# First raw-Bass version of the fused condition, ternary-FFN and residual kernel with hand-placed semaphores over five engines

A Trainium2 kernel in raw Bass, reviewed for correctness before it was run.

## The reference

~~~python
import numpy as np
import jax
import jax.numpy as jnp
def _softmax(x, axis=-1):
    return jax.nn.softmax(x, axis=axis)
def _gelu(x):
    return jax.nn.gelu(x, approximate=True)
def _silu(x):
    return jax.nn.silu(x)
def _sigmoid(x):
    return jax.nn.sigmoid(x)
def _layernorm(x, axis=-1, eps=1e-05):
    m = jnp.mean(x, axis=axis, keepdims=True)
    v = jnp.var(x, axis=axis, keepdims=True)
    return (x - m) / jnp.sqrt(v + eps)
def _scatter_add(tgt, idx, src, axis=0):
    return tgt.at[idx].add(src)
def _segment_sum(src, seg, n):
    return jax.ops.segment_sum(src, seg, n)
kernel_name = 'mk_adaln_ffn_d1_seqx_r8_3069ba'
def setup_inputs(seed: int=0):
    np.random.seed(seed)
    _w = jnp.asarray
    def _rec_inputs():
        import jax
        import jax.numpy as jnp
        _rk = jax.random.key(seed)
        x = -8.015e-05 + 0.9999 * jax.random.normal(jax.random.fold_in(_rk, 1), (32, 32, 256), jnp.float32)
        _lenS = 32 - jax.random.randint(jax.random.fold_in(_rk, 7), (32,), 0, max(1, 32 // 4) + 1, jnp.int32)
        _lenS2 = 32 - jax.random.randint(jax.random.fold_in(_rk, 8), (32,), 0, max(1, 32 // 4) + 1, jnp.int32)
        cond_1024 = 0.00191187 + 0.999416 * jax.random.normal(jax.random.fold_in(_rk, 11), (32, 128), jnp.float32)
        return (x, cond_1024)
    x, cond_1024 = _rec_inputs()
    def _L0_cond_setup():
        import jax, jax.numpy as jnp
        import numpy as np
        B, N, V_DIM, Q_DIM = (32, 100, 256, 128)
        key = jax.random.key(seed)
        k1, k2, k3, k4 = jax.random.split(key, 4)
        v = jax.random.normal(k1, (B, N, V_DIM), dtype=jnp.float32)
        q = jax.random.normal(k2, (B, Q_DIM), dtype=jnp.float32)
        W3 = jax.random.normal(k3, (Q_DIM, V_DIM), dtype=jnp.float32) * (1.0 / np.sqrt(Q_DIM))
        b3 = jnp.zeros((V_DIM,), dtype=jnp.float32)
        W2 = jax.random.normal(k4, (V_DIM, V_DIM), dtype=jnp.float32) * (1.0 / np.sqrt(V_DIM))
        b2 = jnp.zeros((V_DIM,), dtype=jnp.float32)
        return {'v': v, 'q': q, 'W3': W3, 'b3': b3, 'W2': W2, 'b2': b2}
    _L0_cond_all = _L0_cond_setup()
    _L0_cond_in = {k: v for k, v in _L0_cond_all.items() if k in ('W3', 'b3', 'W2', 'b2')}
    del _L0_cond_all
    def _L0_ffn_setup():
        import jax, jax.numpy as jnp
        import numpy as np
        D_MODEL = 256
        D_EXPERT = 1024
        EPS = 1e-08
        def ternary_quant(w):
            scale = jnp.mean(jnp.abs(w)) + EPS
            q = jnp.clip(jnp.round(w / scale), -1.0, 1.0) * scale
            return w + jax.lax.stop_gradient(q - w)
        key = jax.random.key(seed)
        k_x, k_up, k_gate, k_down = jax.random.split(key, 4)
        std_in = 1.0 / np.sqrt(D_MODEL)
        std_exp = 1.0 / np.sqrt(D_EXPERT)
        return {'x': jax.random.normal(k_x, (4, 256, D_MODEL), dtype=jnp.float32), 'W_up': jax.random.normal(k_up, (D_EXPERT, D_MODEL), dtype=jnp.float32) * std_in, 'W_gate': jax.random.normal(k_gate, (D_EXPERT, D_MODEL), dtype=jnp.float32) * std_in, 'W_down': jax.random.normal(k_down, (D_MODEL, D_EXPERT), dtype=jnp.float32) * std_exp}
    _L0_ffn_all = _L0_ffn_setup()
    _L0_ffn_in = {k: v for k, v in _L0_ffn_all.items() if k in ('W_up', 'W_gate', 'W_down')}
    del _L0_ffn_all
    return {'x': x, 'cond_1024': cond_1024, 'L0_cond_W3': _L0_cond_in['W3'], 'L0_cond_b3': _L0_cond_in['b3'], 'L0_cond_W2': _L0_cond_in['W2'], 'L0_cond_b2': _L0_cond_in['b2'], 'L0_ffn_W_up': _L0_ffn_in['W_up'], 'L0_ffn_W_gate': _L0_ffn_in['W_gate'], 'L0_ffn_W_down': _L0_ffn_in['W_down']}
def reference(x, cond_1024, L0_cond_W3, L0_cond_b3, L0_cond_W2, L0_cond_b2, L0_ffn_W_up, L0_ffn_W_gate, L0_ffn_W_down):
    import jax
    import jax.numpy as jnp
    def _L0_cond_ref(v, q, W3, b3, W2, b2):
        import jax, jax.numpy as jnp
        import numpy as np
        B, N, V_DIM, Q_DIM = (32, 100, 256, 128)
        q_emb = jax.nn.relu(q @ W3 + b3)
        n = v.shape[1]
        v_sum = jnp.sum(v, axis=1, keepdims=True)
        x = (n * v + v_sum) * q_emb[:, None, :]
        return jax.nn.relu(x @ W2 + b2)
    def _L0_ffn_ref(x, W_up, W_gate, W_down):
        import jax, jax.numpy as jnp
        import numpy as np
        D_MODEL = 256
        D_EXPERT = 1024
        EPS = 1e-08
        def ternary_quant(w):
            scale = jnp.mean(jnp.abs(w)) + EPS
            q = jnp.clip(jnp.round(w / scale), -1.0, 1.0) * scale
            return w + jax.lax.stop_gradient(q - w)
        wu = ternary_quant(W_up)
        wg = ternary_quant(W_gate)
        wd = ternary_quant(W_down)
        up = jnp.einsum('bsd,ed->bse', x, wu)
        gate = jnp.einsum('bsd,ed->bse', x, wg)
        hidden = jax.nn.silu(up) * gate
        return jnp.einsum('bse,de->bsd', hidden, wd)
    x = x + _L0_ffn_ref(_L0_cond_ref(x, cond_1024, L0_cond_W3, L0_cond_b3, L0_cond_W2, L0_cond_b2), L0_ffn_W_up, L0_ffn_W_gate, L0_ffn_W_down)
    return x
_drawn_inputs = setup_inputs
def setup_inputs(seed=0):
    import zlib
    import numpy as np
    out = dict(_drawn_inputs(seed))
    spreads = {'L0_cond_b3': (0.0, 0.1), 'L0_cond_b2': (0.0, 0.8)}
    factors = {}
    for name, (base, spread) in spreads.items():
        noise = np.random.default_rng([zlib.crc32(name.encode()), seed]).standard_normal(out[name].shape)
        drawn = base * np.exp(spread * noise) if base else spread * noise
        out[name] = jnp.asarray(drawn.astype(out[name].dtype))
    for name, factor in factors.items():
        out[name] = (out[name] * factor).astype(out[name].dtype)
    return out
~~~

## The kernel

A first version; none has passed the check yet.

The kernel computes the conditioning layer, the ternary-quantised gated FFN and the residual in one launch, with features on partitions and tokens on the free dimension. The weights become -1, 0 or 1 on chip, and their scales are applied later, at the SiLU, the gate product and the final add. Activations are split into a rounded float32r part and a float32r remainder, so fast matmuls keep near-fp32 accuracy. Per-stage semaphores let the DMAs, ScalarE, VectorE and TensorE overlap, and the eight PSUM banks are rotated by hand.

~~~python
import concourse.bass as bass
from concourse import mybir
from contextlib import ExitStack
def adaln_ffn_kernel(nc: bass.Bass, x_t: bass.AP, small: bass.AP, w2: bass.AP,
                     w_up: bass.AP, w_gate: bass.AP, w_down: bass.AP, out: bass.AP):
    f32, f32r, bf16 = mybir.dt.float32, mybir.dt.float32r, mybir.dt.bfloat16
    ALU, ACT, AX = mybir.AluOpType, mybir.ActivationFunctionType, mybir.AxisListType
    P = 128
    NB, NTOK = small.shape[1] - 2 * P - 4, 32
    NQ, DT, QT = x_t.shape[1:]
    BQ = QT // NTOK
    ET = w_up.shape[1]
    HT = 2 * QT
    STEPS = 2 * ET
    LAG = 3
    NW = ET * DT * P
    NCH = 4
    CT = ET // NCH
    COUNT = float(P * NW)
    EPS = 1e-8
    WB = 4
    UP, GATE, DOWN = range(3)
    w_dram = [w_up, w_gate, w_down]
    ctx = ExitStack()
    with ctx:
        def sb(name, shape, dt):
            return ctx.enter_context(nc.sbuf_tensor(name, shape, dt))
        def sem(name):
            return ctx.enter_context(nc.semaphore(name))
        sm = sb("sm", list(small.shape), f32)
        w3_sb = sm[:, 0:2 * P]
        cond_sb = sm[:, 2 * P:2 * P + NB]
        b3_sb = sm[:, 2 * P + NB:2 * P + NB + 2]
        b2_sb = sm[:, 2 * P + NB + 2:2 * P + NB + 4]
        w2_sb = sb("w2_sb", [P, DT, DT * P], f32)
        x_sb = sb("x_sb", [P, NQ, DT, QT], f32)
        w_sb = [sb(f"w_sb{m}", [P, ET, DT, P], f32) for m in range(3)]
        neg = sb("neg", [P, CT, DT, P], bf16)
        neg2 = sb("neg2", [P, CT, DT, P], bf16)
        tern = [sb(f"tern{m}", [P, ET, DT, P], f32r) for m in range(3)]
        junk = sb("junk", [P, CT, DT, P], bf16)
        ones = sb("ones", [P, P], f32)
        warm = sb("warm", [P, HT], bf16)
        abs_sum = sb("abs_sum", [P, 3, NCH], f32)
        thr = sb("thr", [P, 3, 2], f32)
        scale = sb("scale", [P, 3], f32)
        q_emb = sb("q_emb", [P, DT, NB], f32)
        v_sum = sb("v_sum", [P, DT, NB], f32)
        xc = sb("xc", [P, NQ, DT, QT], f32)
        h = sb("h", [P, DT, NQ, QT], f32)
        h_hi = sb("h_hi", [P, DT, NQ, QT], f32r)
        h_lo = sb("h_lo", [P, DT, NQ, QT], f32r)
        hid = sb("hid", [P, STEPS, HT], f32)
        hid_hi = sb("hid_hi", [P, STEPS, HT], f32r)
        hid_lo = sb("hid_lo", [P, STEPS, HT], f32r)
        y_sb = sb("y_sb", [P, NQ, DT, QT], f32)
        bank = [ctx.enter_context(nc.psum_tensor(f"bank{i}", [P, HT], f32)) for i in range(8)]
        Q_BANK, SUM_BANK, WARM_BANK = 6, 7, 5
        w2_bank = [[0, 1], [2, 3], [4, 5], [4, 5]]
        y_bank = [[4, 5], [6, 7]]
        s_small, s_w2, s_out = sem("s_small"), sem("s_w2"), sem("s_out")
        s_x = [sem(f"s_x{q}") for q in range(NQ)]
        s_w = [[sem(f"s_w{m}_{c}") for c in range(NCH)] for m in range(3)]
        s_const = sem("s_const")
        s_q = sem("s_q")
        s_qemb = sem("s_qemb")
        s_vsum = sem("s_vsum")
        s_xs = sem("s_xs")
        s_xc = sem("s_xc")
        s_hp = sem("s_hp")
        s_h = sem("s_h")
        s_hlo = sem("s_hlo")
        s_abs = sem("s_abs")
        s_sum = sem("s_sum")
        s_thr = sem("s_thr")
        s_neg = sem("s_neg")
        s_tern = sem("s_tern")
        s_up = sem("s_up")
        s_silu = sem("s_silu")
        s_gate = sem("s_gate")
        s_hid = sem("s_hid")
        s_hihi = sem("s_hihi")
        s_hilo = sem("s_hilo")
        s_y = sem("s_y")
        s_fin = sem("s_fin")
        block = ctx.enter_context(nc.Block())
        def chunk(t, c):
            return t[:, c * CT:(c + 1) * CT, :, :]
        def half(t, hf):
            return t[:, 2 * hf:2 * hf + 2, :, :]
        @block.sync
        def _(sp):
            sp.dma_start(sm[:], small).then_inc(s_small, 16)
            sp.dma_start(x_sb[:, 0], x_t[:, 0]).then_inc(s_x[0], 16)
            sp.dma_start(w2_sb[:], w2).then_inc(s_w2, 16)
            sp.dma_start(x_sb[:, 1], x_t[:, 1]).then_inc(s_x[1], 16)
            for c in range(NCH):
                sp.dma_start(chunk(w_sb[UP], c), chunk(w_up, c)).then_inc(s_w[UP][c], 16)
            for q in range(2, NQ):
                sp.dma_start(x_sb[:, q], x_t[:, q]).then_inc(s_x[q], 16)
            for m in (GATE, DOWN):
                for c in range(NCH):
                    sp.dma_start(chunk(w_sb[m], c), chunk(w_dram[m], c)).then_inc(s_w[m][c], 16)
            n = 0
            for hf in range(2):
                for d in range(DT):
                    n += 1
                    sp.wait_ge(s_fin, n)
                    sp.dma_start(half(out, hf)[:, :, d], half(y_sb, hf)[:, :, d]).then_inc(s_out, 16)
            sp.wait_ge(s_out, 16 * n)
        @block.gpsimd
        def _(pool):
            nc.gpsimd.memset(warm[:], 0.0)
            nc.gpsimd.memset(ones[:], 1.0).then_inc(s_const, 1)
        @block.scalar
        def _(act):
            def abs_chunks(m, cs):
                for c in cs:
                    act.wait_ge(s_w[m][c], 16)
                    nc.scalar.activation(junk[:], chunk(w_sb[m], c), ACT.Abs,
                                         accum_out=abs_sum[:, m, c:c + 1]).then_inc(s_abs, 1)
            def h_quarter(q):
                for d in range(DT):
                    act.wait_ge(s_hp, DT * q + d + 1)
                    ps = bank[w2_bank[q][d]][:, 0:QT]
                    nc.scalar.activation(h[:, d, q], ps, ACT.Relu, bias=b2_sb[:, d:d + 1])
                    nc.scalar.activation(h_hi[:, d, q], ps, ACT.Relu, bias=b2_sb[:, d:d + 1]).then_inc(s_h, 1)
            def silu(i):
                act.wait_ge(s_up, i + 1)
                nc.scalar.activation(hid[:, i], bank[i % WB][:, :], ACT.Silu,
                                     scale=scale[:, UP:UP + 1]).then_inc(s_silu, 1)
            act.wait_ge(s_small, 16)
            abs_chunks(UP, range(NCH))
            h_quarter(0)
            h_quarter(1)
            act.wait_ge(s_thr, 1)
            for i in range(4):
                silu(i)
            h_quarter(2)
            silu(4)
            silu(5)
            h_quarter(3)
            silu(6)
            silu(7)
            abs_chunks(GATE, range(NCH))
            for i in range(8, 12):
                silu(i)
            abs_chunks(DOWN, range(NCH))
            for i in range(12, STEPS):
                silu(i)
            for i in range(STEPS):
                act.wait_ge(s_hid, i + 1)
                nc.scalar.activation(hid_hi[:, i], hid[:, i], ACT.Copy).then_inc(s_hihi, 1)
        @block.vector
        def _(dve):
            def x_quarter(q):
                bs = slice(BQ * q, BQ * (q + 1))
                dve.wait_ge(s_x[q], 16)
                xv = x_sb[:, q].rearrange("p d (b n) -> p d b n", n=NTOK)
                nc.vector.tensor_reduce(v_sum[:, :, bs], xv, AX.X, ALU.add).then_inc(s_vsum, 1)
                dve.wait_ge(s_vsum, q + 1)
                for d in range(DT):
                    last = nc.vector.scalar_tensor_tensor(
                        out=xc[:, q, d].rearrange("p (b n) -> p b n", n=NTOK), in0=xv[:, d], scalar=float(NTOK),
                        in1=v_sum[:, d, bs].unsqueeze(2).to_broadcast([P, BQ, NTOK]), op0=ALU.mult, op1=ALU.add)
                last.then_inc(s_xs, 1)
                dve.wait_ge(s_xs, q + 1)
                nc.vector.tensor_tensor(
                    xc[:, q].rearrange("p d (b n) -> p d b n", n=NTOK),
                    xc[:, q].rearrange("p d (b n) -> p d b n", n=NTOK),
                    q_emb[:, :, bs].unsqueeze(3).to_broadcast([P, DT, BQ, NTOK]), ALU.mult).then_inc(s_xc, 1)
            def h_low(q):
                dve.wait_ge(s_h, DT * (q + 1))
                nc.vector.tensor_tensor(h_lo[:, :, q], h[:, :, q], h_hi[:, :, q].bitcast(f32),
                                        ALU.subtract).then_inc(s_hlo, 1)
            def thresholds(m):
                dve.wait_ge(s_sum, m + 1)
                ps = bank[SUM_BANK][:, 0:1]
                nc.vector.tensor_scalar(thr[:, m, 0:1], ps, 0.5 / COUNT, 0.5 * EPS, ALU.mult, ALU.add)
                nc.vector.tensor_scalar(thr[:, m, 1:2], ps, -0.5 / COUNT, -0.5 * EPS, ALU.mult, ALU.add)
                nc.vector.tensor_scalar(scale[:, m:m + 1], ps, 1.0 / COUNT, EPS, ALU.mult,
                                        ALU.add).then_inc(s_thr, 1)
                dve.wait_ge(s_thr, m + 1)
            def ternary(m):
                for c in range(NCH):
                    n = NCH * m + c
                    ng = (neg, neg2)[c % 2]
                    nc.vector.tensor_scalar(ng[:], chunk(w_sb[m], c), thr[:, m, 1:2], None,
                                            ALU.is_lt).then_inc(s_neg, 1)
                    dve.wait_ge(s_neg, n + 1)
                    nc.vector.scalar_tensor_tensor(
                        out=chunk(tern[m], c), in0=chunk(w_sb[m], c), scalar=thr[:, m, 0:1], in1=ng[:],
                        op0=ALU.is_gt, op1=ALU.subtract).then_inc(s_tern, 1)
            dve.wait_ge(s_q, 1)
            for d in range(DT):
                last = nc.vector.tensor_scalar(q_emb[:, d], bank[Q_BANK][:, NB * d:NB * (d + 1)],
                                               b3_sb[:, d:d + 1], 0.0, ALU.add, ALU.max)
            last.then_inc(s_qemb, 1)
            dve.wait_ge(s_qemb, 1)
            x_quarter(0)
            x_quarter(1)
            thresholds(UP)
            ternary(UP)
            h_low(0)
            h_low(1)
            x_quarter(2)
            x_quarter(3)
            h_low(2)
            h_low(3)
            thresholds(GATE)
            ternary(GATE)
            thresholds(DOWN)
            ternary(DOWN)
            def finish(hf):
                for d in range(DT):
                    dve.wait_ge(s_y, DT * hf + d + 1)
                    nc.vector.scalar_tensor_tensor(
                        out=half(y_sb, hf)[:, :, d],
                        in0=bank[y_bank[hf][d]][:, :].rearrange("p (q t) -> p q t", q=2),
                        scalar=scale[:, DOWN:DOWN + 1], in1=half(x_sb, hf)[:, :, d],
                        op0=ALU.mult, op1=ALU.add).then_inc(s_fin, 1)
            def hidden_low(i):
                dve.wait_ge(s_hihi, i + 1)
                nc.vector.tensor_tensor(hid_lo[:, i], hid[:, i], hid_hi[:, i].bitcast(f32),
                                        ALU.subtract).then_inc(s_hilo, 1)
            for i in range(STEPS):
                dve.wait_ge(s_gate, i + 1)
                dve.wait_ge(s_silu, i + 1)
                nc.vector.scalar_tensor_tensor(
                    out=hid[:, i], in0=bank[i % WB][:, :], scalar=scale[:, GATE:GATE + 1], in1=hid[:, i],
                    op0=ALU.mult, op1=ALU.mult).then_inc(s_hid, 1)
                if i:
                    hidden_low(i - 1)
                if i == ET + LAG:
                    finish(0)
            hidden_low(STEPS - 1)
            finish(1)
        @block.tensor
        def _(pe):
            def sum_matrix(m):
                pe.wait_ge(s_abs, NCH * (m + 1))
                if m:
                    pe.wait_ge(s_thr, m)
                for c in range(NCH):
                    last = nc.tensor.matmul(bank[SUM_BANK][:, 0:1], ones[:], abs_sum[:, m, c:c + 1],
                                            start=(c == 0), stop=(c == NCH - 1))
                last.then_inc(s_sum, 1)
            def w2_quarter(q):
                pe.wait_ge(s_xc, q + 1)
                if q == 3:
                    pe.wait_ge(s_h, DT * 3)
                for d in range(DT):
                    for k in range(DT):
                        last = nc.tensor.matmul(bank[w2_bank[q][d]][:, 0:QT], w2_sb[:, k, P * d:P * (d + 1)],
                                                xc[:, q, k], start=(k == 0), stop=(k == DT - 1))
                    last.then_inc(s_hp, 1)
            def h_tile(m, i):
                hf, e = divmod(i, ET)
                qs = slice(2 * hf, 2 * hf + 2)
                n = 0
                for k in range(DT):
                    for part in (h_hi, h_lo):
                        last = nc.tensor.matmul(bank[i % WB][:, :], tern[m][:, e, k],
                                                part[:, k, qs], start=(n == 0), stop=(n == 2 * DT - 1))
                        n += 1
                return last
            def up(i):
                if i == 0:
                    pe.wait_ge(s_hlo, 2)
                if i == ET:
                    pe.wait_ge(s_hlo, 4)
                if i < ET and i % CT == 0:
                    pe.wait_ge(s_tern, i // CT + 1)
                if i >= WB:
                    pe.wait_ge(s_silu, i - WB + 1)
                h_tile(UP, i).then_inc(s_up, 1)
            def gate(i):
                if i < ET and i % CT == 0:
                    pe.wait_ge(s_tern, NCH + i // CT + 1)
                if i < WB:
                    pe.wait_ge(s_silu, STEPS - WB + i + 1)
                else:
                    pe.wait_ge(s_hid, i - WB + 1)
                h_tile(GATE, i).then_inc(s_gate, 1)
            def down(i):
                hf, e = divmod(i, ET)
                if hf == 0 and e % CT == 0:
                    pe.wait_ge(s_tern, 2 * NCH + e // CT + 1)
                pe.wait_ge(s_hilo, i + 1)
                for d in range(DT):
                    for n, part in enumerate((hid_hi, hid_lo)):
                        last = nc.tensor.matmul(bank[y_bank[hf][d]][:, :], tern[DOWN][:, e, d], part[:, i],
                                                start=(e == 0 and n == 0), stop=(e == ET - 1 and n == 1),
                                                )
                    if e == ET - 1:
                        last.then_inc(s_y, 1)
            pe.wait_ge(s_const, 1)
            for _ in range(8):
                nc.tensor.matmul(bank[WARM_BANK][:, :], warm[:, 0:P], warm[:, :], start=True, stop=True)
            pe.wait_ge(s_small, 16)
            for d in range(DT):
                last = nc.tensor.matmul(bank[Q_BANK][:, NB * d:NB * (d + 1)], w3_sb[:, P * d:P * (d + 1)],
                                        cond_sb, start=True, stop=True)
            last.then_inc(s_q, 1)
            pe.wait_ge(s_w2, 16)
            w2_quarter(0)
            w2_quarter(1)
            sum_matrix(UP)
            for i in range(4):
                up(i)
            w2_quarter(2)
            up(4)
            up(5)
            w2_quarter(3)
            up(6)
            up(7)
            for i in range(8, 12):
                up(i)
            sum_matrix(GATE)
            for i in range(12, STEPS):
                up(i)
            sum_matrix(DOWN)
            for i in range(STEPS + LAG):
                if i < STEPS:
                    gate(i)
                if i == LAG:
                    pe.wait_ge(s_thr, 3)
                if i >= LAG:
                    down(i - LAG)
def kernel(x, cond_1024, L0_cond_W3, L0_cond_b3, L0_cond_W2, L0_cond_b2, L0_ffn_W_up, L0_ffn_W_gate, L0_ffn_W_down):
    import numpy as np
    import concourse.bacc as bacc
    from concourse import mybir
    from concourse.bass_utils import run_bass_kernel_spmd
    P, NQ, DT = 128, 4, 2
    B, N, D = x.shape
    E = L0_ffn_W_up.shape[0]
    QT = B * N // NQ
    ET = E // P
    def lay(a):
        return np.ascontiguousarray(a)
    arrays = {
        "x_t": lay(np.asarray(x).reshape(NQ, QT, DT, P).transpose(3, 0, 2, 1)),
        "small": lay(np.concatenate([np.asarray(L0_cond_W3), np.asarray(cond_1024).T,
                                     np.asarray(L0_cond_b3).reshape(DT, P).T,
                                     np.asarray(L0_cond_b2).reshape(DT, P).T], axis=1)),
        "w2": lay(np.asarray(L0_cond_W2).reshape(DT, P, D).transpose(1, 0, 2)),
        "w_up": lay(np.asarray(L0_ffn_W_up).reshape(ET, P, DT, P).transpose(3, 0, 2, 1)),
        "w_gate": lay(np.asarray(L0_ffn_W_gate).reshape(ET, P, DT, P).transpose(3, 0, 2, 1)),
        "w_down": lay(np.asarray(L0_ffn_W_down).reshape(DT, P, ET, P).transpose(3, 2, 0, 1)),
    }
    nc = bacc.Bacc("TRN2", target_bir_lowering=False, num_devices=1)
    args = [nc.dram_tensor(name, a.shape, mybir.dt.from_np(a.dtype), kind="ExternalInput").ap()
            for name, a in arrays.items()]
    y = nc.dram_tensor("y_t", (P, NQ, DT, QT), mybir.dt.float32, kind="ExternalOutput").ap()
    adaln_ffn_kernel(nc, *args, y)
    got = run_bass_kernel_spmd(nc, [arrays], core_ids=[0]).results[0]["y_t"]
    return lay(got.transpose(1, 3, 2, 0)).reshape(B, N, D)
~~~

## The check

The check is the build for the chip, then a run in the instruction-level simulator with its race detector on. The run must end, and the outputs must be finite and agree with the reference within bounds. The ways it can end:

A. it passes
B. a data race: two accesses to the same memory (SBUF, PSUM or DRAM) that nothing orders, a PSUM bank conflict among them
C. a semaphore race: a wait that different increments can meet, or an increment or clear that is not ordered with a wait and can change what the wait sees
D. deadlock or hang: instructions wait on each other for ever, whether the build finds the cycle, the simulator stops, or the run times out
E. NaN or inf turns up in an output or on the way
F. wrong values: finite, but they differ from the reference by more than the check allows
G. a read of memory that was never written or still holds another tile's data, or an access out of bounds
H. the build refuses the kernel: no space, an operand or instruction that the hardware rules do not allow, or a check of the builder such as low-precision accumulation
I. the chip stops the program with an error

## The review, before the run

**Space.** Per partition the tensors add up to about 205,030 bytes. The three `hid` buffers take 98,304, `w_sb` and `tern` 24,576 each, the three `h` buffers 24,576. The Trainium skill's SBUF page gives about 208 KiB (212,992) usable, so they fit with roughly 8 KB to spare. Eight `[P, 512]` fp32 banks fill PSUM exactly. About 40 semaphores are used.

**Layouts.** `w_up` arrives as (p_d, et, dt, p_e), so `tern[m][:, e, k]` is a correct lhsT. `w_down` arrives as (p_e, et, dt, p_d), which matches `tern[DOWN][:, e, d]`. `COUNT` = 128 * 2048 = 262,144, the true weight count. The output transpose inverts the layout of `x_t`.

**PSUM banks 0–3.** W2 quarters 0 and 1 use them first. `up(0)` waits `s_hlo >= 2`; `h_low(1)` waited `s_h >= 4`, so ScalarE has finished all four banks. `up(i)` for i >= 4 waits `s_silu >= i-3`. `gate(i)` for i < 4 waits `s_silu >= 13+i`, the reader of `up(12+i)`; later gates wait `s_hid >= i-3`. All are exact.

**PSUM banks 4–7.** Quarter 3 reuses banks 4 and 5 after `s_h >= 6`. `down(0)` reuses them after `up(8)` waited `s_hlo >= 4`, which covers `s_h` = 8. Bank 7 is guarded by `pe.wait_ge(s_thr, m)` and, before `down`, by `pe.wait_ge(s_thr, 3)`. Bank 6 was drained before `s_qemb`. `finish(0)` reads 4 and 5 while TensorE writes 6 and 7.

**Accumulation groups.** Each h tile has its own bank. `down` starts only at e == 0, n == 0 in each bank. The two starts in `Q_BANK` write disjoint columns and neither accumulates, so clearing the bank's bits loses no data.

**Counts and order.** `s_tern` reaches 12; the waits use 1–4, 5–8 and 9–12. `s_abs` reaches 12 and `s_sum` 3. `s_y` reaches 4, and `finish` waits 1 to 4. `s_out` is waited only at its full 64. Every input DMA has its own semaphore.

**Deadlock.** ScalarE and TensorE interleave alike: silu 0–3, quarter 2, 4–5, quarter 3, 6–7. `up(8..11)` do not need the GATE sum. `up(12)` needs silu(8), which follows the GATE abs pass. In the last loop `down(i-3)` needs `hidden_low(i-3)`, which runs in VectorE trip i-2 and needs only `gate(i-2)`. `finish(0)` runs in trip 11, after `gate(11)`, which TensorE issues after `down(7)`. No cycle found.

**Same-engine hazards.** Each VectorE read of its own result has a wait: `s_qemb`, `s_vsum`, `s_xs`, `s_thr`, `s_neg`, and `s_hihi` for `hid`. When `neg` is rewritten for chunk c+2, the `s_neg` wait of chunk c+1 already implies that the reader of chunk c finished. VectorE's use of `w_sb` and `b3_sb` is ordered transitively through `s_sum` and `s_q`.

**Least trust.** `junk` is written by successive `Abs` activations with no wait on the previous one. Nobody reads it, and the Trainium skill's PSUM page calls the ScalarE queue strict FIFO, so the write-after-write order should stand. A detector that asks for a semaphore there would object. The second doubt is `h_tile`, which pairs a `[P, 512]` output with a `[P, 2, 256]` moving operand. Sizes agree and the operand is contiguous.

**Strided overlap.** The output DMA of d = 0 interleaves with VectorE's write of d = 1 in `y_sb`, but the bytes are disjoint.

**Numerics.** The hi and lo parts are produced in float32r, and ternary values are exact in it. Strict comparisons send the 0.5 tie to zero, as round-half-even does. A summation difference near 1e-7 could flip hardly any weight. `accum_out` is fp32 although `junk` is bf16. No read of unwritten memory was found: every slice read is written first.

Chances: A 0.73, B 0.10, C 0.01, D 0.02, E 0.01, F 0.03, G 0.01, H 0.08, I 0.01.

Forecast: A

## The result

The version failed with a data race.

~~~text
RaceCondition: Single-core race (core 0)
WRITE(junk) without proper synchronization with prior op WRITE(junk) which is Activation instruction #1, but this WRITE is only synchronized with Activation instructions through #0.
Prior Instruction I-87 : ACT Activation wait:S[s_w0_0]>=16 out=[dt.bfloat16@junk_set:[[512, 128], [1, 512]], dt.float32@abs_sum_set:[[12, 128], [1, 1]]] in=[dt.float32@w_sb0_set:[[2048, 128], [1, 512]], 0, 1, 0] func=ActivationFunctionType.Abs  update:S[s_abs]++1
Current Instruction I-89 : ACT Activation wait:S[s_w0_1]>=16 out=[dt.bfloat16@junk_set:[[512, 128], [1, 512]], dt.float32@abs_sum_set+1:[[12, 128], [1, 1]]] in=[dt.float32@w_sb0_set+512:[[2048, 128], [1, 512]], 0, 1, 0] func=ActivationFunctionType.Abs  update:S[s_abs]++1
~~~

## The repair

A later version passed the same check. Against the failing version:

~~~diff
--- before.py
+++ after.py
@@ -38,7 +38,6 @@
         neg = sb("neg", [P, CT, DT, P], bf16)
         neg2 = sb("neg2", [P, CT, DT, P], bf16)
         tern = [sb(f"tern{m}", [P, ET, DT, P], f32r) for m in range(3)]
-        junk = sb("junk", [P, CT, DT, P], bf16)
         ones = sb("ones", [P, P], f32)
         warm = sb("warm", [P, HT], bf16)
         abs_sum = sb("abs_sum", [P, 3, NCH], f32)
@@ -117,7 +116,7 @@
             def abs_chunks(m, cs):
                 for c in cs:
                     act.wait_ge(s_w[m][c], 16)
-                    nc.scalar.activation(junk[:], chunk(w_sb[m], c), ACT.Abs,
+                    nc.scalar.activation(chunk(tern[m], c), chunk(w_sb[m], c), ACT.Abs,
                                          accum_out=abs_sum[:, m, c:c + 1]).then_inc(s_abs, 1)
             def h_quarter(q):
                 for d in range(DT):
~~~

## Which parts matter

Each of these was run through the same check:

- only the part of the repair at lines 120 to 120 (from `nc.scalar.activation(junk[:], chunk(w_sb[m], c), ACT.Abs,`) of the failing version: passed the check

## Why

**The fault.** `junk = sb("junk", [P, CT, DT, P], bf16)` is one buffer of 2 * 2 * 128 = 512 bf16 elements per partition. `abs_chunks` uses it as the throw-away output of every `Abs` pass: `nc.scalar.activation(junk[:], chunk(w_sb[m], c), ACT.Abs,`. Twelve activations (three matrices, four chunks each) therefore write the same bytes.

The only wait in that loop is `act.wait_ge(s_w[m][c], 16)`. That semaphore is raised by the weight DMA on the sync engine, and this DMA waits for nothing from ScalarE. `.then_inc(s_abs, 1)` does announce completion, but ScalarE never waits on `s_abs`; only `sum_matrix` on TensorE does.

**The message.** I-87 waits on `s_w0_0`, so it is `m = UP`, `c = 0`. I-89 waits on `s_w0_1` and reads `w_sb0_set+512`, so it is `c = 1`. Both write `junk_set:[[512, 128], [1, 512]]`, a complete overlap. Their accumulator outputs are different columns (`abs_sum_set` and `abs_sum_set+1`), so `abs_sum` is not the conflict. Nothing that I-89 waits for implies that I-87 has finished, hence "only synchronized with Activation instructions through #0". For this buffer the detector did not take program order on one engine as ordering of the writes.

The tool stopped at the first pair. By reading, ten of the eleven neighbouring pairs have the same gap: three inside each matrix, and the step from GATE to DOWN. There `silu(8)` to `silu(11)` wait for `up(8)` to `up(11)`, which TensorE issues before `sum_matrix(GATE)`. Only the step from UP to GATE is covered, because `act.wait_ge(s_thr, 1)` leads back through `s_sum` to `s_abs >= 4`.

**The repair.** The changed line 120 sends each `Abs` output to `chunk(tern[m], c)`. The twelve passes then write twelve disjoint regions, so no two activations of this loop overlap. The partial run shows that this line alone passes.

The borrowed memory is safe because `tern` is not yet in use. VectorE overwrites `tern[m]` in `ternary(m)`, after `thresholds(m)` has waited `s_sum >= m + 1`. TensorE raises `s_sum` to that value only after `pe.wait_ge(s_abs, NCH * (m + 1))`, when all four passes of that matrix have completed. TensorE reads `tern` only after `s_tern`. The `Abs` values are thus replaced before anyone reads them.

This removes the overlap; it does not hide it from the check. Deleting the declaration of `junk` is tidying: it returns 1,024 bytes per partition and has no part in the cure.

**Alternatives, not run.** A wait `act.wait_ge(s_abs, NCH * m + c)` before each pass would order the writes at the cost of some overlap. Twelve separate scratch chunks would need 11,264 bytes more per partition, which exceeds the roughly 8 KB left by the review's count.

**Not settled.** The runs do not show whether the detector would have reported the later pairs.

## On a chip

No harm is to be expected on a chip: `junk` has no reader, and the `abs_sum` columns that matter are disjoint, so the order in which the scratch writes land cannot change a result. This rests on the code alone, and no chip run is shown; here only the checker objects.

## The review in hindsight

The review found the exact place, named it as the one deserving least trust, and even wrote "A detector that asks for a semaphore there would object." It still gave B only 0.10 and forecast A.

The step that went wrong is "so the write-after-write order should stand". It took a first-in, first-out queue as enough to order the two writes, which this detector did not accept, and added "Nobody reads it". A missing reader bears on the harm, but a detector of overlapping accesses does not need one. The stated check includes such a detector.

The code gave the hint before any run. On VectorE the overlapping same-engine accesses are ordered by semaphore waits, such as `dve.wait_ge(s_xs, q + 1)` before the in-place rewrite of `xc`, and `neg` alternates with `neg2` behind `s_neg`. The review's same-engine paragraph covered VectorE only. The same question put to ScalarE finds that its only wait between two `Abs` passes of one matrix is on a DMA semaphore, with no link back to the earlier pass.

## What to carry to other kernels

In raw Bass, list every buffer that one engine writes more than once, scratch outputs included, and find the wait that proves the earlier write complete; program order on ScalarE did not satisfy this check. A wait on a DMA semaphore gives no such proof unless the DMA was itself issued after a wait or an explicit drain that covers the earlier write. Here, sending the throw-away output to disjoint memory whose real writer comes later, behind an existing semaphore chain, removed the conflict without a new wait; before borrowing memory elsewhere, check every earlier and later reader and writer of it. Do not extend the rule blindly to TensorE: the eight warm-up matmuls into one bank have no wait between them, and the repaired version passed with them.
